# Re-staggered software pipeline of the two-layer graph-attention kernel: Scalar, Vector and Tensor engine step orders and stage lags rearranged

A Trainium2 kernel in raw Bass, reviewed for correctness before it was run.

## The reference

~~~python
import numpy as np
import jax
import jax.numpy as jnp
def _softmax(x, axis=-1):
    return jax.nn.softmax(x, axis=axis)
def _gelu(x):
    return jax.nn.gelu(x, approximate=True)
def _silu(x):
    return jax.nn.silu(x)
def _sigmoid(x):
    return jax.nn.sigmoid(x)
def _layernorm(x, axis=-1, eps=1e-05):
    m = jnp.mean(x, axis=axis, keepdims=True)
    v = jnp.var(x, axis=axis, keepdims=True)
    return (x - m) / jnp.sqrt(v + eps)
def _scatter_add(tgt, idx, src, axis=0):
    return tgt.at[idx].add(src)
def _segment_sum(src, seg, n):
    return jax.ops.segment_sum(src, seg, n)
kernel_name = 'mk_adj_resnorm_d1_adj_r2_26c6dd'
def setup_inputs(seed: int=0):
    np.random.seed(seed)
    _w = jnp.asarray
    def _rec_inputs():
        import jax
        import jax.numpy as jnp
        _gk = jax.random.key(seed)
        x = -1.394e-06 + 0.9999 * jax.random.normal(jax.random.fold_in(_gk, 1), (64, 128, 256), jnp.float32)
        _a = jax.random.bernoulli(jax.random.fold_in(_gk, 2), 0.03125, (64, 128, 128))
        adj = _a.astype(jnp.int32)
        return (x, adj)
    x, adj = _rec_inputs()
    def _L0_gnn_setup():
        import jax, jax.numpy as jnp
        import numpy as np
        NEG_INF = -1000000000.0
        NEG_SLOPE = 0.2
        def gat_layer(x, mask, W, a_src, a_dst, bias, concat):
            B, N, _ = x.shape
            H, F = a_src.shape
            xl = (x @ W).reshape(B, N, H, F)
            asrc = jnp.einsum('bnhf,hf->bnh', xl, a_src)
            adst = jnp.einsum('bnhf,hf->bnh', xl, a_dst)
            e = jax.nn.leaky_relu(asrc[:, :, None, :] + adst[:, None, :, :], NEG_SLOPE)
            e = jnp.where(mask[..., None], e, NEG_INF)
            attn = jax.nn.softmax(e, axis=1)
            out = jnp.einsum('bsdh,bshf->bdhf', attn, xl)
            if concat:
                out = out.reshape(B, N, H * F)
            else:
                out = out.mean(axis=2)
            return out + bias
        key = jax.random.key(seed)
        ks = jax.random.split(key, 10)
        B, N, Din, Fh, H, Dout = (8, 512, 256, 128, 4, 256)
        s = 0.05
        return {'adj': jax.random.randint(ks[0], (B, N, N), 0, 2, dtype=jnp.int32), 'x': jax.random.normal(ks[1], (B, N, Din), dtype=jnp.float32), 'W1': jax.random.normal(ks[2], (Din, H * Fh), dtype=jnp.float32) * s, 'att_src1': jax.random.normal(ks[3], (H, Fh), dtype=jnp.float32) * s, 'att_dst1': jax.random.normal(ks[4], (H, Fh), dtype=jnp.float32) * s, 'b1': jax.random.normal(ks[5], (H * Fh,), dtype=jnp.float32) * s, 'W2': jax.random.normal(ks[6], (H * Fh, Dout), dtype=jnp.float32) * s, 'att_src2': jax.random.normal(ks[7], (1, Dout), dtype=jnp.float32) * s, 'att_dst2': jax.random.normal(ks[8], (1, Dout), dtype=jnp.float32) * s, 'b2': jax.random.normal(ks[9], (Dout,), dtype=jnp.float32) * s}
    _L0_gnn_all = _L0_gnn_setup()
    _L0_gnn_in = {k: v for k, v in _L0_gnn_all.items() if k in ('W1', 'att_src1', 'att_dst1', 'b1', 'W2', 'att_src2', 'att_dst2', 'b2')}
    del _L0_gnn_all
    return {'x': x, 'adj': adj, 'L0_gnn_W1': _L0_gnn_in['W1'], 'L0_gnn_att_src1': _L0_gnn_in['att_src1'], 'L0_gnn_att_dst1': _L0_gnn_in['att_dst1'], 'L0_gnn_b1': _L0_gnn_in['b1'], 'L0_gnn_W2': _L0_gnn_in['W2'], 'L0_gnn_att_src2': _L0_gnn_in['att_src2'], 'L0_gnn_att_dst2': _L0_gnn_in['att_dst2'], 'L0_gnn_b2': _L0_gnn_in['b2']}
def reference(x, adj, L0_gnn_W1, L0_gnn_att_src1, L0_gnn_att_dst1, L0_gnn_b1, L0_gnn_W2, L0_gnn_att_src2, L0_gnn_att_dst2, L0_gnn_b2):
    import jax
    import jax.numpy as jnp
    def _L0_gnn_ref(adj, x, W1, att_src1, att_dst1, b1, W2, att_src2, att_dst2, b2):
        import jax, jax.numpy as jnp
        import numpy as np
        NEG_INF = -1000000000.0
        NEG_SLOPE = 0.2
        def gat_layer(x, mask, W, a_src, a_dst, bias, concat):
            B, N, _ = x.shape
            H, F = a_src.shape
            xl = (x @ W).reshape(B, N, H, F)
            asrc = jnp.einsum('bnhf,hf->bnh', xl, a_src)
            adst = jnp.einsum('bnhf,hf->bnh', xl, a_dst)
            e = jax.nn.leaky_relu(asrc[:, :, None, :] + adst[:, None, :, :], NEG_SLOPE)
            e = jnp.where(mask[..., None], e, NEG_INF)
            attn = jax.nn.softmax(e, axis=1)
            out = jnp.einsum('bsdh,bshf->bdhf', attn, xl)
            if concat:
                out = out.reshape(B, N, H * F)
            else:
                out = out.mean(axis=2)
            return out + bias
        B, N, _ = adj.shape
        mask = (adj > 0) | jnp.eye(N, dtype=bool)[None]
        h = jax.nn.elu(gat_layer(x, mask, W1, att_src1, att_dst1, b1, concat=True))
        h = gat_layer(h, mask, W2, att_src2, att_dst2, b2, concat=False)
        return h
    x = _layernorm(x + _L0_gnn_ref(adj, x, L0_gnn_W1, L0_gnn_att_src1, L0_gnn_att_dst1, L0_gnn_b1, L0_gnn_W2, L0_gnn_att_src2, L0_gnn_att_dst2, L0_gnn_b2), axis=-1)
    return x
_drawn_inputs = setup_inputs
def setup_inputs(seed=0):
    import zlib
    import numpy as np
    out = dict(_drawn_inputs(seed))
    spreads = {}
    factors = {'L0_gnn_att_dst1': 3.336, 'L0_gnn_att_dst2': 5.181}
    for name, (base, spread) in spreads.items():
        noise = np.random.default_rng([zlib.crc32(name.encode()), seed]).standard_normal(out[name].shape)
        drawn = base * np.exp(spread * noise) if base else spread * noise
        out[name] = jnp.asarray(drawn.astype(out[name].dtype))
    for name, factor in factors.items():
        out[name] = (out[name] * factor).astype(out[name].dtype)
    return out
~~~

## The kernel before

This version passed the check below.

~~~python
from contextlib import ExitStack
import concourse.bass as bass
from concourse import mybir
P = 128
ALU = mybir.AluOpType
ACT = mybir.ActivationFunctionType
AX = mybir.AxisListType
F32 = mybir.dt.float32
F32R = mybir.dt.float32r
BF16 = mybir.dt.bfloat16
I32 = mybir.dt.int32
NEG_SLOPE = 0.2
LN_EPS = 1e-5
MASKED = -(2.0 ** 100)
def gat_block_program(nc, x, xT, adj, W1, att_src1, att_dst1, b1, W2, att_src2, att_dst2, b2, out):
    PAIRS, N, PAIR, D = x.shape
    B = PAIRS * PAIR
    H, F = att_src1.shape
    HF = H * F
    DO = W2.shape[1]
    assert N == P and F == P and D % P == 0 and DO == D
    KC = D // P
    HG = 2
    HH = H // HG
    GW = HH * F + 2 * HH
    NS = 2 * H
    SPLIT = 3
    R = SPLIT * NS
    W2C = DO + 2
    RING = 8
    BODY = RING
    LAST = 6
    ctx = ExitStack()
    with ctx:
        def sb(name, shape, dt=F32):
            return ctx.enter_context(nc.sbuf_tensor(name, shape, dt))
        def psum(name, shape, dt=F32):
            return ctx.enter_context(nc.psum_tensor(name, shape, dt))
        def sem(name):
            return ctx.enter_context(nc.semaphore(name))
        w1 = sb("w1", [P, KC, HG, GW])
        w1_hi = sb("w1_hi", [P, KC, HG, GW], F32R)
        w1_lo = sb("w1_lo", [P, KC, HG, GW], F32R)
        w2 = sb("w2", [P, H, W2C])
        w2_hi = sb("w2_hi", [P, H, W2C], F32R)
        w2_lo = sb("w2_lo", [P, H, W2C], F32R)
        bias1 = sb("bias1", [P, HG, GW])
        bias2 = sb("bias2", [P, W2C])
        att1 = sb("att1", [P, 2, HG, HH * F])
        att2 = sb("att2", [P, 2, DO])
        prod1 = sb("prod1", [P, 2, KC, HG, HH * F])
        prod2 = sb("prod2", [P, 2, H, DO])
        b1_all = sb("b1_all", [P, HF])
        b2_all = sb("b2_all", [P, DO])
        ones = sb("ones", [P, P])
        ident = sb("ident", [P, P])
        ident_bf = sb("ident_bf", [P, P], BF16)
        mask_ident = sb("mask_ident", [P, H, P], BF16)
        edge_limit = sb("edge_limit", [P, P])
        row_sel = sb("row_sel", [R, NS])
        sel_src = sb("sel_src", [R, H, P], BF16)
        sel_dst = sb("sel_dst", [R, H, P], BF16)
        minus_half = sb("minus_half", [P, 1])
        ln_eps = sb("ln_eps", [P, 1])
        zeros = sb("zeros", [P, NS])
        minus_one = sb("minus_one", [P, 1])
        x_sb = sb("x_sb", [P, RING, D])
        xT_sb = sb("xT_sb", [P, RING, KC, P])
        adj_sb = sb("adj_sb", [P, RING, P], I32)
        no_edge = sb("no_edge", [P, RING, P], BF16)
        xT_hi = sb("xT_hi", [P, 2, KC, P], F32R)
        xT_lo = sb("xT_lo", [P, 2, KC, P], F32R)
        xl = sb("xl", [P, 4, HG, GW])
        parts = sb("parts", [P, 2, SPLIT, NS], BF16)
        rest = sb("rest", [P, 2, NS])
        score_rows = sb("score_rows", [R, 2, P], BF16)
        score1 = sb("score1", [P, 2, H, P])
        lrelu1 = sb("lrelu1", [P, 2, H, P])
        negmax1 = sb("negmax1", [P, 2, H])
        prob1 = sb("prob1", [P, 2, H, P])
        den1 = sb("den1", [P, 2, H])
        rden1 = sb("rden1", [P, 2, H])
        attn1 = sb("attn1", [P, 2, H, P])
        attn1T = sb("attn1T", [P, 2, H, P])
        expu = sb("expu", [P, 2, H, P])
        hT = sb("hT", [P, 2, H, P])
        hT_hi = sb("hT_hi", [P, 2, H, P], F32R)
        hT_lo = sb("hT_lo", [P, 2, H, P], F32R)
        xl2 = sb("xl2", [P, 2, W2C])
        score2 = sb("score2", [P, 2, P])
        lrelu2 = sb("lrelu2", [P, 2, P])
        negmax2 = sb("negmax2", [P, 2])
        prob2 = sb("prob2", [P, 2, P])
        den2 = sb("den2", [P, 2])
        rden2 = sb("rden2", [P, 2])
        prob2T = sb("prob2T", [P, 2, P])
        resid = sb("resid", [P, 2, D])
        stats = sb("stats", [P, 2, 6])
        meanvar = sb("meanvar", [P, 2, 2])
        vareps = sb("vareps", [P, 2])
        rstd = sb("rstd", [P, 2])
        y_sb = sb("y_sb", [P, 4, D])
        ps_small = psum("ps_small", [P, 512])
        ps_xl = psum("ps_xl", [P, HG, 512])
        ps_z1 = psum("ps_z1", [P, H, P])
        ps_pT = psum("ps_pT", [P, H, P])
        ps_u = psum("ps_u", [P, H, P])
        ps_xl2 = psum("ps_xl2", [P, 512])
        ps_l2 = psum("ps_l2", [P, 512])
        ps_z2 = ps_small[:, 0:P]
        ps_rows = ps_small[0:R, 0:P].bitcast(BF16)[:, 0:P]
        ps_p2T = ps_l2[:, 0:P]
        ps_u2 = ps_l2[:, 0:DO]
        w1_in = sem("w1_in")
        w2_in = sem("w2_in")
        consts_ready = sem("consts_ready")
        prod1_ready = sem("prod1_ready")
        prod2_ready = sem("prod2_ready")
        w1_ready = sem("w1_ready")
        w2_ready = sem("w2_ready")
        colsum_ready = sem("colsum_ready")
        setup_step = sem("setup_step")
        x_in = [sem(f"x_in{k}") for k in range(RING // PAIR)]
        xT_in = [sem(f"xT_in{k}") for k in range(RING // PAIR)]
        adj_in = [sem(f"adj_in{k}") for k in range(RING // PAIR)]
        y_out = [sem(f"y_out{k}") for k in range(2)]
        xl_made = sem("xl_made")
        rows_made = sem("rows_made")
        z1_made = sem("z1_made")
        pT_made = sem("pT_made")
        u_made = sem("u_made")
        xl2_made = sem("xl2_made")
        z2_made = sem("z2_made")
        p2T_made = sem("p2T_made")
        u2_made = sem("u2_made")
        score1_done = sem("score1_done")
        prob1_done = sem("prob1_done")
        attn1T_done = sem("attn1T_done")
        rows_done = sem("rows_done")
        expu_done = sem("expu_done")
        h_hi_done = sem("h_hi_done")
        score2_done = sem("score2_done")
        prob2_done = sem("prob2_done")
        prob2T_done = sem("prob2T_done")
        mask_done = sem("mask_done")
        x_hi_done = sem("x_hi_done")
        xl_done = sem("xl_done")
        lrelu1_done = sem("lrelu1_done")
        lrelu2_done = sem("lrelu2_done")
        max1_done = sem("max1_done")
        rden1_done = sem("rden1_done")
        hT_done = sem("hT_done")
        xl2_done = sem("xl2_done")
        max2_done = sem("max2_done")
        rden2_done = sem("rden2_done")
        resid_done = sem("resid_done")
        stats_done = sem("stats_done")
        meanvar_done = sem("meanvar_done")
        y_done = sem("y_done")
        hi_done = sem("hi_done")
        rest_done = sem("rest_done")
        mid_done = sem("mid_done")
        parts_done = sem("parts_done")
        attn1_done = sem("attn1_done")
        x_lo_done = sem("x_lo_done")
        h_lo_done = sem("h_lo_done")
        vareps_done = sem("vareps_done")
        rstd_done = sem("rstd_done")
        STEPS = B + LAST
        LOOP0 = LAST + 4
        LOOPS = (B - 2 * PAIR - LOOP0) // BODY
        LOOP1 = LOOP0 + LOOPS * BODY
        def run_steps(eng, step):
            for t in range(LOOP0):
                step(0, t)
            with eng.Fori(0, LOOPS, 1) as i:
                for k in range(LOOP0, LOOP0 + BODY):
                    step(i, k)
            for t in range(LOOP1, STEPS):
                step(0, t)
        def live(t, lag):
            return not isinstance(t, int) or 0 <= t - lag < B
        def begun(t, lag):
            return not isinstance(t, int) or t >= lag
        block = ctx.enter_context(nc.Block())
        @block.sync
        def _(sp):
            def pair_of(ap, q):
                if isinstance(q, int):
                    return ap[q]
                return ap[bass.ds(q, 1)].rearrange("q n k d -> (q n) k d")
            def load_xT(q, k):
                slot = k % (RING // PAIR)
                if k * PAIR >= RING:
                    sp.wait_ge(x_lo_done, q * PAIR + PAIR - RING)
                sp.dma_start(xT_sb[:, slot * PAIR:slot * PAIR + PAIR].rearrange("p g c n -> p g (c n)"),
                             pair_of(xT, q)).then_inc(xT_in[slot], 16)
            def load_adj(q, k):
                slot = k % (RING // PAIR)
                if k * PAIR >= RING:
                    sp.wait_ge(mask_done, q + 1 - RING // PAIR)
                sp.dma_start(adj_sb[:, slot * PAIR:slot * PAIR + PAIR, :], pair_of(adj, q)).then_inc(adj_in[slot], 16)
            def load_x(q, k):
                slot = k % (RING // PAIR)
                if k * PAIR >= RING:
                    sp.wait_ge(resid_done, q * PAIR + PAIR - RING)
                sp.dma_start(x_sb[:, slot * PAIR:slot * PAIR + PAIR, :], pair_of(x, q)).then_inc(x_in[slot], 16)
            def step(i, k):
                t = BODY * i + k
                q = BODY // PAIR * i
                if k % PAIR == 0 and live(t, -2 * PAIR):
                    load_xT(q + k // PAIR + 2, k // PAIR + 2)
                    load_adj(q + k // PAIR + 2, k // PAIR + 2)
                if k % PAIR == 0 and live(t, 0):
                    load_x(q + k // PAIR, k // PAIR)
                if (k - LAST) % PAIR == PAIR - 1 and live(t, LAST):
                    slot = (k - LAST) // PAIR % 2
                    sp.wait_ge(y_done, t - LAST + 1)
                    sp.dma_start(pair_of(out, q + (k - LAST) // PAIR),
                                 y_sb[:, slot * PAIR:slot * PAIR + PAIR, :]).then_inc(y_out[slot], 16)
            load_xT(0, 0)
            for c in range(KC):
                sp.dma_start(w1[:, c, :, 0:HH * F],
                             W1[c * P:(c + 1) * P, :].rearrange("p (j n) -> p j n", j=HG)).then_inc(w1_in, 16)
            load_adj(0, 0)
            load_xT(1, 1)
            load_adj(1, 1)
            run_steps(sp, step)
            for s in y_out:
                sp.wait_ge(s, 16 * (PAIRS // 2))
        @block.gpsimd
        def _(pool):
            nc.gpsimd.memset(ones[:], 1.0).then_inc(consts_ready, 1)
            nc.gpsimd.memset(edge_limit[:], 0.0).then_inc(consts_ready, 1)
            pool.wait_ge(consts_ready, 2)
            nc.gpsimd.affine_select(out=ident[:], in_=ones[:], compare_op=ALU.is_equal, fill=0.0, base=0,
                                    pattern=[[-1, P]], channel_multiplier=1).then_inc(consts_ready, 1)
            nc.gpsimd.affine_select(out=edge_limit[:], in_=edge_limit[:], compare_op=ALU.not_equal, fill=-3e38, base=0,
                                    pattern=[[-1, P]], channel_multiplier=1).then_inc(consts_ready, 1)
            nc.gpsimd.memset(bias1[:], 0.0).then_inc(consts_ready, 1)
            nc.gpsimd.memset(minus_half[:], -0.5).then_inc(consts_ready, 1)
            nc.gpsimd.memset(minus_one[:], -1.0).then_inc(consts_ready, 1)
            nc.gpsimd.memset(ln_eps[:], LN_EPS).then_inc(consts_ready, 1)
            nc.gpsimd.memset(zeros[:], 0.0).then_inc(consts_ready, 1)
            pool.wait_ge(w1_in, 16 * 5)
            for c in range(KC):
                nc.gpsimd.tensor_tensor(prod1[:, 1, c], w1[:, c, :, 0:HH * F], att1[:, 1], ALU.mult).then_inc(prod1_ready, 1)
            def split_x(i, k):
                t = BODY * i + k
                if begun(t, 2):
                    pool.wait_ge(xl_made, t - 1)
                pool.wait_ge(x_hi_done, t + 1)
                nc.gpsimd.tensor_tensor(xT_lo[:, k % 2], xT_sb[:, k % RING], xT_hi[:, k % 2].bitcast(F32),
                                        ALU.subtract).then_inc(x_lo_done, 1)
            def step(i, k):
                t = BODY * i + k
                if live(t, 0):
                    src = xl[:, k % 4, :, HH * F:GW]
                    b = k % 2
                    hi, mid, lo = (parts[:, b, p, :].rearrange("p (j c) -> p j c", j=HG) for p in range(SPLIT))
                    no_shift = zeros[:].rearrange("p (j c) -> p j c", j=HG)
                    rst = rest[:, b, :].rearrange("p (j c) -> p j c", j=HG)
                    pool.wait_ge(xl_done, t + 1)
                    if begun(t, 2):
                        pool.wait_ge(rows_made, t - 1)
                    nc.gpsimd.tensor_tensor(hi, src, no_shift, ALU.add).then_inc(hi_done, 1)
                    pool.wait_ge(hi_done, t + 1)
                    nc.gpsimd.tensor_tensor(rst, src, hi, ALU.subtract).then_inc(rest_done, 1)
                    pool.wait_ge(rest_done, t + 1)
                    nc.gpsimd.tensor_tensor(mid, rst, no_shift, ALU.add).then_inc(mid_done, 1)
                    pool.wait_ge(mid_done, t + 1)
                    nc.gpsimd.tensor_tensor(lo, rst, mid, ALU.subtract).then_inc(parts_done, 1)
                if live(t, 1):
                    b = (k - 1) % 2
                    pool.wait_ge(rden1_done, t)
                    if begun(t, 3):
                        pool.wait_ge(pT_made, t - 2)
                    nc.gpsimd.tensor_tensor(attn1[:, b], prob1[:, b],
                                            rden1[:, b, :].unsqueeze(2).broadcast_to([P, H, P]),
                                            ALU.mult).then_inc(attn1_done, 1)
                if live(t, -1):
                    split_x(i, k + 1)
                if t_is(t, 0):
                    layer2_products()
                if live(t, 2):
                    b = (k - 2) % 2
                    if begun(t, 4):
                        pool.wait_ge(xl2_made, t - 3)
                    pool.wait_ge(h_hi_done, t - 1)
                    nc.gpsimd.tensor_tensor(hT_lo[:, b], hT[:, b], hT_hi[:, b].bitcast(F32), ALU.subtract).then_inc(h_lo_done, 1)
                if live(t, 5):
                    b = (k - 5) % 2
                    pool.wait_ge(meanvar_done, t - 4)
                    nc.gpsimd.tensor_tensor(vareps[:, b:b + 1], meanvar[:, b, 1:2], ln_eps[:], ALU.add).then_inc(vareps_done, 1)
                    pool.wait_ge(vareps_done, t - 4)
                    if begun(t, 7):
                        pool.wait_ge(y_done, t - 6)
                    nc.gpsimd.tensor_tensor(rstd[:, b:b + 1], vareps[:, b:b + 1], minus_half[:],
                                            ALU.pow).then_inc(rstd_done, 1)
            def layer2_products():
                pool.wait_ge(w2_in, 16 * 4)
                for s in range(2):
                    nc.gpsimd.tensor_tensor(prod2[:, s], w2[:, :, 0:DO], att2[:, s, :].unsqueeze(1).broadcast_to([P, H, DO]),
                                            ALU.mult).then_inc(prod2_ready, 1)
            split_x(0, 0)
            run_steps(pool, step)
        @block.scalar
        def _(act):
            act.dma_start(att1[:, 0], att_src1.rearrange("h f -> (h f)").partition_broadcast(P)).then_inc(w1_in, 16)
            act.dma_start(att1[:, 1], att_dst1.rearrange("h f -> (h f)").partition_broadcast(P)).then_inc(w1_in, 16)
            act.dma_start(b1_all[:], b1.partition_broadcast(P)).then_inc(w1_in, 16)
            act.dma_start(w2[:, :, 0:DO], W2.rearrange("(h p) n -> p h n", p=P)).then_inc(w2_in, 16)
            act.dma_start(att2[:, 0, :], att_src2.rearrange("h f -> (h f)").partition_broadcast(P)).then_inc(w2_in, 16)
            act.dma_start(att2[:, 1, :], att_dst2.rearrange("h f -> (h f)").partition_broadcast(P)).then_inc(w2_in, 16)
            act.dma_start(b2_all[:], b2.partition_broadcast(P)).then_inc(w2_in, 16)
            act.wait_ge(consts_ready, 9)
            def step(i, k):
                t = BODY * i + k
                if live(t, 2):
                    b = (k - 2) % 2
                    act.wait_ge(pT_made, t - 1)
                    if begun(t, 4):
                        act.wait_ge(u_made, t - 3)
                    nc.scalar.copy(attn1T[:, b], ps_pT[:, :, :]).then_inc(attn1T_done, 1)
                if live(t, 4):
                    b = (k - 4) % 2
                    act.wait_ge(z2_made, t - 3)
                    if begun(t, 6):
                        act.wait_ge(lrelu2_done, t - 5)
                    nc.scalar.activation(score2[:, b], ps_z2, ACT.Identity, bias=xl2[:, b, DO + 1:DO + 2]).then_inc(score2_done, 1)
                if live(t, 1):
                    b = (k - 1) % 2
                    act.wait_ge(max1_done, t)
                    if begun(t, 3):
                        act.wait_ge(attn1_done, t - 2)
                    for h in range(H):
                        last = nc.scalar.activation(prob1[:, b, h], lrelu1[:, b, h], ACT.Exp, bias=negmax1[:, b, h:h + 1],
                                                    accum_out=den1[:, b, h:h + 1])
                    last.then_inc(prob1_done, 1)
                if live(t, 4):
                    b = (k - 4) % 2
                    act.wait_ge(max2_done, t - 3)
                    if begun(t, 6):
                        act.wait_ge(p2T_made, t - 5)
                        act.wait_ge(rden2_done, t - 5)
                    nc.scalar.activation(prob2[:, b], lrelu2[:, b], ACT.Exp, bias=negmax2[:, b:b + 1],
                                         accum_out=den2[:, b:b + 1]).then_inc(prob2_done, 1)
                if live(t, 2):
                    b = (k - 2) % 2
                    act.wait_ge(u_made, t - 1)
                    if begun(t, 4):
                        act.wait_ge(hT_done, t - 3)
                    nc.scalar.activation(expu[:, b], ps_u[:, :, :], ACT.Exp, bias=minus_one[:, 0:1]).then_inc(expu_done, 1)
                if live(t, 0):
                    b = k % 2
                    act.wait_ge(rows_made, t + 1)
                    if begun(t, 2):
                        act.wait_ge(z1_made, t - 1)
                    nc.scalar.copy(score_rows[:, b], ps_rows).then_inc(rows_done, 1)
                if live(t, 4):
                    b = (k - 4) % 2
                    act.wait_ge(p2T_made, t - 3)
                    if begun(t, 6):
                        act.wait_ge(u2_made, t - 5)
                    nc.scalar.copy(prob2T[:, b], ps_p2T).then_inc(prob2T_done, 1)
                if live(t, 2):
                    b = (k - 2) % 2
                    act.wait_ge(hT_done, t - 1)
                    if begun(t, 4):
                        act.wait_ge(xl2_made, t - 3)
                    nc.scalar.copy(hT_hi[:, b], hT[:, b]).then_inc(h_hi_done, 1)
                if live(t, 0):
                    b = k % 2
                    act.wait_ge(z1_made, t + 1)
                    if begun(t, 2):
                        act.wait_ge(lrelu1_done, t - 1)
                    nc.scalar.copy(score1[:, b], ps_z1[:, :, :]).then_inc(score1_done, 1)
            run_steps(act, step)
        @block.vector
        def _(dve):
            done = [0]
            def settle(last):
                done[0] += 1
                last.then_inc(setup_step, 1)
                dve.wait_ge(setup_step, done[0])
            def high_x(i, k):
                t = BODY * i + k
                dve.wait_ge(xT_in[k // PAIR % (RING // PAIR)], 16 * (i + k // RING + 1))
                if begun(t, 2):
                    dve.wait_ge(xl_made, t - 1)
                nc.vector.tensor_copy(xT_hi[:, k % 2], xT_sb[:, k % RING]).then_inc(x_hi_done, 1)
            def layer2_weights():
                dve.wait_ge(prod2_ready, 2)
                nc.vector.tensor_reduce(w2[:, :, DO:DO + 1], prod2[:, 0], AX.X, ALU.add)
                settle(nc.vector.tensor_reduce(w2[:, :, DO + 1:DO + 2], prod2[:, 1], AX.X, ALU.add))
                settle(nc.vector.tensor_copy(w2_hi[:], w2[:]))
                nc.vector.tensor_tensor(w2_lo[:], w2[:], w2_hi[:].bitcast(F32), ALU.subtract).then_inc(w2_ready, 1)
            def layer2_bias():
                dve.wait_ge(colsum_ready, 1)
                nc.vector.tensor_tensor(bias2[:, 0:DO], b2_all[:], ps_xl2[:, 0:DO], ALU.subtract)
                settle(nc.vector.tensor_scalar(bias2[:, DO:W2C], ps_xl2[:, DO:W2C], -1.0, None, ALU.mult))
            def step(i, k):
                t = BODY * i + k
                if live(t, 1):
                    b = (k - 1) % 2
                    dve.wait_ge(score1_done, t)
                    if begun(t, 3):
                        dve.wait_ge(prob1_done, t - 2)
                    nc.vector.scalar_tensor_tensor(lrelu1[:, b], score1[:, b], NEG_SLOPE, ps_z1[:, :, :], ALU.mult,
                                                   ALU.max).then_inc(lrelu1_done, 1)
                    dve.wait_ge(lrelu1_done, t)
                    nc.vector.tensor_reduce(negmax1[:, b], lrelu1[:, b], AX.X, ALU.max, negate=True).then_inc(max1_done, 1)
                if live(t, 4):
                    b = (k - 4) % 2
                    dve.wait_ge(score2_done, t - 3)
                    if begun(t, 6):
                        dve.wait_ge(prob2_done, t - 5)
                    nc.vector.scalar_tensor_tensor(lrelu2[:, b], score2[:, b], NEG_SLOPE, score2[:, b], ALU.mult,
                                                   ALU.max).then_inc(lrelu2_done, 1)
                if live(t, 0):
                    dve.wait_ge(xl_made, t + 1)
                    if begun(t, 4):
                        dve.wait_ge(u_made, t - 3)
                    nc.vector.tensor_tensor(xl[:, k % 4], ps_xl[:, :, 0:GW], bias1[:], ALU.add).then_inc(xl_done, 1)
                if live(t, 4):
                    b = (k - 4) % 2
                    dve.wait_ge(lrelu2_done, t - 3)
                    nc.vector.tensor_reduce(negmax2[:, b:b + 1], lrelu2[:, b], AX.X, ALU.max, negate=True).then_inc(max2_done, 1)
                if live(t, -1):
                    high_x(i, k + 1)
                if live(t, 1):
                    b = (k - 1) % 2
                    dve.wait_ge(prob1_done, t)
                    if begun(t, 3):
                        dve.wait_ge(attn1_done, t - 2)
                    nc.vector.reciprocal(rden1[:, b], den1[:, b]).then_inc(rden1_done, 1)
                if live(t, 5):
                    b = (k - 5) % 2
                    dve.wait_ge(x_in[(k - 5) // PAIR % (RING // PAIR)], 16 * (i + (k - 5) // RING + 1))
                    dve.wait_ge(rden2_done, t - 4)
                    dve.wait_ge(u2_made, t - 4)
                    if begun(t, 7):
                        dve.wait_ge(y_done, t - 6)
                    nc.vector.scalar_tensor_tensor(resid[:, b], ps_u2, rden2[:, b:b + 1], x_sb[:, (k - 5) % RING],
                                                   ALU.mult, ALU.add).then_inc(resid_done, 1)
                    dve.wait_ge(resid_done, t - 4)
                    nc.vector.bn_stats(stats[:, b], resid[:, b]).then_inc(stats_done, 1)
                if live(t, 4):
                    b = (k - 4) % 2
                    dve.wait_ge(prob2_done, t - 3)
                    nc.vector.reciprocal(rden2[:, b:b + 1], den2[:, b:b + 1]).then_inc(rden2_done, 1)
                if t_is(t, 2):
                    layer2_bias()
                if live(t, 5):
                    dve.wait_ge(stats_done, t - 4)
                if live(t, 3):
                    b = (k - 3) % 2
                    dve.wait_ge(xl2_made, t - 2)
                    if begun(t, 5):
                        dve.wait_ge(u2_made, t - 4)
                    nc.vector.tensor_tensor(xl2[:, b], ps_xl2[:, 0:W2C], bias2[:], ALU.add).then_inc(xl2_done, 1)
                if live(t, 5):
                    b = (k - 5) % 2
                    nc.vector.bn_aggr(meanvar[:, b], stats[:, b]).then_inc(meanvar_done, 1)
                if live(t, 2):
                    b = (k - 2) % 2
                    dve.wait_ge(expu_done, t - 1)
                    if begun(t, 4):
                        dve.wait_ge(h_lo_done, t - 3)
                    nc.vector.scalar_tensor_tensor(hT[:, b], expu[:, b], 1.0, ps_u[:, :, :], ALU.min, ALU.max).then_inc(hT_done, 1)
                if k % PAIR == 1 and live(t, -1):
                    make_masks(i, k + 1)
                if live(t, 6):
                    b, slot = (k - 6) % 2, (k - 6) % 4
                    dve.wait_ge(rstd_done, t - 5)
                    if begun(t, 10):
                        dve.wait_ge(y_out[slot // PAIR], 16 * (BODY // 4 * i + (k - 6) // 4))
                    nc.vector.tensor_scalar(y_sb[:, slot, :], resid[:, b, :], meanvar[:, b, 0:1], rstd[:, b:b + 1],
                                            ALU.subtract, ALU.mult).then_inc(y_done, 1)
                if t_is(t, 1):
                    layer2_weights()
            def make_masks(i, k):
                t = BODY * i + k
                slot = k % RING
                dve.wait_ge(adj_in[slot // PAIR], 16 * (i + k // RING + 1))
                if begun(t, RING):
                    dve.wait_ge(z2_made, t + PAIR - RING)
                nc.vector.tensor_tensor(no_edge[:, slot:slot + PAIR, :], adj_sb[:, slot:slot + PAIR, :],
                                        edge_limit[:].unsqueeze(1).broadcast_to([P, PAIR, P]), ALU.is_le).then_inc(mask_done, 1)
            dve.wait_ge(consts_ready, 9)
            nc.vector.tensor_copy(ident_bf[:], ident[:])
            nc.vector.tensor_scalar(mask_ident[:], ident[:].unsqueeze(1).broadcast_to([P, H, P]), MASKED, None, ALU.mult)
            settle(nc.vector.tensor_reduce(row_sel[:], ident[0:R, 0:R].rearrange("r (p c) -> r c p", c=NS), AX.X, ALU.add))
            chosen = row_sel[:].rearrange("r (j s h) -> r j s h", j=HG, s=2)
            for s, sel in ((0, sel_src), (1, sel_dst)):
                for j in range(HG):
                    nc.vector.tensor_copy(sel[:, j * HH:(j + 1) * HH, :], chosen[:, j, s, :].unsqueeze(2).broadcast_to([R, HH, P]))
            high_x(0, 0)
            make_masks(0, 0)
            dve.wait_ge(w1_in, 16 * 5)
            for c in range(KC):
                last = nc.vector.tensor_tensor(prod1[:, 0, c], w1[:, c, :, 0:HH * F], att1[:, 0], ALU.mult)
            settle(last)
            dve.wait_ge(prod1_ready, KC)
            for s in range(2):
                for c in range(KC):
                    last = nc.vector.tensor_reduce(w1[:, c, :, HH * F + s * HH:HH * F + (s + 1) * HH],
                                                   prod1[:, s, c].rearrange("p j (h f) -> p j h f", f=F), AX.X, ALU.add)
            settle(last)
            settle(nc.vector.tensor_copy(w1_hi[:], w1[:]))
            nc.vector.tensor_tensor(w1_lo[:], w1[:], w1_hi[:].bitcast(F32), ALU.subtract).then_inc(w1_ready, 1)
            settle(nc.vector.tensor_scalar(bias1[:, :, 0:HH * F], b1_all[:].rearrange("p (j n) -> p j n", j=HG), 1.0, None,
                                           ALU.add))
            run_steps(dve, step)
        @block.tensor
        def _(pe):
            def step(i, k):
                t = BODY * i + k
                if live(t, 0):
                    pe.wait_ge(x_lo_done, t + 1)
                    if begun(t, 1):
                        pe.wait_ge(xl_done, t)
                    for j in range(HG):
                        for c in range(KC):
                            x_hi, x_lo, w_hi, w_lo = xT_hi[:, k % 2, c, :], xT_lo[:, k % 2, c, :], w1_hi[:, c, j, :], w1_lo[:, c, j, :]
                            nc.tensor.matmul(ps_xl[:, j, 0:GW], x_hi, w_hi, start=(c == 0), stop=False)
                            nc.tensor.matmul(ps_xl[:, j, 0:GW], x_hi, w_lo, start=False, stop=False)
                            last = nc.tensor.matmul(ps_xl[:, j, 0:GW], x_lo, w_hi, start=False, stop=(c == KC - 1))
                    last.then_inc(xl_made, 1)
                if live(t, 2):
                    b = (k - 2) % 2
                    pe.wait_ge(attn1T_done, t - 1)
                    if begun(t, 3):
                        pe.wait_ge(hT_done, t - 2)
                    for h in range(H):
                        j, hh = h // HH, h % HH
                        last = nc.tensor.matmul(ps_u[:, h, :], xl[:, (k - 2) % 4, j, hh * F:(hh + 1) * F], attn1T[:, b, h],
                                                start=True, stop=True)
                    last.then_inc(u_made, 1)
                if live(t, 3):
                    b = (k - 3) % 2
                    pe.wait_ge(h_lo_done, t - 2)
                    if begun(t, 4):
                        pe.wait_ge(xl2_done, t - 3)
                    for h in range(H):
                        h_hi, h_lo, w_hi, w_lo = hT_hi[:, b, h], hT_lo[:, b, h], w2_hi[:, h, :], w2_lo[:, h, :]
                        nc.tensor.matmul(ps_xl2[:, 0:W2C], h_hi, w_hi, start=(h == 0), stop=False)
                        nc.tensor.matmul(ps_xl2[:, 0:W2C], h_hi, w_lo, start=False, stop=False)
                        last = nc.tensor.matmul(ps_xl2[:, 0:W2C], h_lo, w_hi, start=False, stop=(h == H - 1))
                    last.then_inc(xl2_made, 1)
                if live(t, 0):
                    pe.wait_ge(parts_done, t + 1)
                    if begun(t, 4):
                        pe.wait_ge(score2_done, t - 3)
                    nc.tensor.transpose(ps_rows, parts[:, k % 2].rearrange("p a b -> p (a b)"), ident_bf[:]).then_inc(rows_made, 1)
                if live(t, 4):
                    b = (k - 4) % 2
                    pe.wait_ge(prob2_done, t - 3)
                    if begun(t, 5):
                        pe.wait_ge(resid_done, t - 4)
                    nc.tensor.transpose(ps_p2T, prob2[:, b], ident[:]).then_inc(p2T_made, 1)
                if live(t, 0):
                    b = k % 2
                    pe.wait_ge(mask_done, BODY // PAIR * i + k // PAIR + 1)
                    pe.wait_ge(rows_done, t + 1)
                    if begun(t, 1):
                        pe.wait_ge(lrelu1_done, t)
                    z = ps_z1[:].rearrange("p h d -> p (h d)")
                    nc.tensor.matmul(z, no_edge[:, k % RING], mask_ident[:].rearrange("p h d -> p (h d)"), start=True, stop=False)
                    nc.tensor.matmul(z, score_rows[:, b], sel_dst[:].rearrange("p h d -> p (h d)"), start=False, stop=False)
                    for h in range(H):
                        last = nc.tensor.matmul(ps_z1[:, h, :], sel_src[:, h], score_rows[:, b], start=False, stop=(h == H - 1))
                    last.then_inc(z1_made, 1)
                if live(t, 4):
                    b = (k - 4) % 2
                    pe.wait_ge(prob2T_done, t - 3)
                    nc.tensor.matmul(ps_u2, prob2T[:, b], xl2[:, b, 0:DO], start=True, stop=True).then_inc(u2_made, 1)
                if live(t, 1):
                    b = (k - 1) % 2
                    pe.wait_ge(attn1_done, t)
                    if begun(t, 2):
                        pe.wait_ge(attn1T_done, t - 1)
                    for h in range(H):
                        last = nc.tensor.transpose(ps_pT[:, h, :], attn1[:, b, h], ident[:])
                    last.then_inc(pT_made, 1)
                if live(t, 3):
                    b = (k - 3) % 2
                    pe.wait_ge(xl2_done, t - 2)
                    if begun(t, 3) and live(t, 0):
                        pe.wait_ge(rows_done, t + 1)
                    if begun(t, 4):
                        pe.wait_ge(score2_done, t - 3)
                    nc.tensor.matmul(ps_z2, no_edge[:, (k - 3) % RING], mask_ident[:, 0, :], start=True, stop=False)
                    nc.tensor.matmul(ps_z2, xl2[:, b, DO:DO + 1].broadcast_to([P, P]), ident[:],
                                     start=False, stop=True).then_inc(z2_made, 1)
                if t_is(t, 1):
                    layer2_column_sums()
            def layer2_column_sums():
                pe.wait_ge(w2_ready, 1)
                for h in range(H):
                    last = nc.tensor.matmul(ps_xl2[:, 0:W2C], ones[:], w2[:, h, :], start=(h == 0), stop=(h == H - 1))
                last.then_inc(colsum_ready, 1)
            pe.wait_ge(consts_ready, 9)
            pe.wait_ge(w1_ready, 1)
            run_steps(pe, step)
def t_is(t, number):
    return isinstance(t, int) and t == number
_WEIGHTS = ['L0_gnn_W1', 'L0_gnn_att_src1', 'L0_gnn_att_dst1', 'L0_gnn_b1', 'L0_gnn_W2', 'L0_gnn_att_src2',
            'L0_gnn_att_dst2', 'L0_gnn_b2']
def kernel(**inputs):
    import numpy as _np
    import concourse.bacc as _bacc
    from concourse import mybir as _mybir
    from concourse.bass_utils import run_bass_kernel_spmd as _run
    nc = _bacc.Bacc("TRN2", target_bir_lowering=False, num_devices=1)
    x, adj = _np.asarray(inputs['x']), _np.asarray(inputs['adj'])
    B, N, D = x.shape
    laid = {
        'x': x.reshape(B // 2, 2, N, D).transpose(0, 2, 1, 3),
        'xT': x.reshape(B // 2, 2, N, D // P, P).transpose(0, 4, 1, 3, 2).reshape(B // 2, P, 2, -1),
        'adj': adj.reshape(B // 2, 2, N, N).transpose(0, 2, 1, 3),
    }
    for name in _WEIGHTS:
        laid[name] = _np.asarray(inputs[name])
    arrays, args = {}, []
    for name, a in laid.items():
        a = _np.ascontiguousarray(a)
        arrays[f"in_{name}_dram"] = a
        args.append(nc.dram_tensor(f"in_{name}_dram", a.shape, _mybir.dt.from_np(a.dtype), kind="ExternalInput").ap())
    args.append(nc.dram_tensor("out_0_dram", (B // 2, N, 2, D), _mybir.dt.float32, kind="ExternalOutput").ap())
    gat_block_program(nc, *args)
    r = _run(nc, [arrays], core_ids=[0])
    return r.results[0]["out_0_dram"].transpose(0, 2, 1, 3).reshape(B, N, D)
~~~

## The change

The change shortens the software pipeline's critical path. The Scalar and Vector work on first-layer scores, first-layer softmax, attention transposes and second-layer scores moves to the end of the step that produces its input, one step earlier than before. On the Vector engine the `hT` activation moves ahead of the second-layer evacuation, so the next layer's operands are split sooner. On the Tensor engine the last head of the second-layer product is issued after the `prob2` transpose, so the accumulation fills time that would otherwise go to waiting.

~~~diff
--- before.py
+++ after.py
@@ -315,29 +315,8 @@
             act.dma_start(b2_all[:], b2.partition_broadcast(P)).then_inc(w2_in, 16)
             act.wait_ge(consts_ready, 9)
             def step(i, k):
                 t = BODY * i + k
-                if live(t, 2):
-                    b = (k - 2) % 2
-                    act.wait_ge(pT_made, t - 1)
-                    if begun(t, 4):
-                        act.wait_ge(u_made, t - 3)
-                    nc.scalar.copy(attn1T[:, b], ps_pT[:, :, :]).then_inc(attn1T_done, 1)
-                if live(t, 4):
-                    b = (k - 4) % 2
-                    act.wait_ge(z2_made, t - 3)
-                    if begun(t, 6):
-                        act.wait_ge(lrelu2_done, t - 5)
-                    nc.scalar.activation(score2[:, b], ps_z2, ACT.Identity, bias=xl2[:, b, DO + 1:DO + 2]).then_inc(score2_done, 1)
-                if live(t, 1):
-                    b = (k - 1) % 2
-                    act.wait_ge(max1_done, t)
-                    if begun(t, 3):
-                        act.wait_ge(attn1_done, t - 2)
-                    for h in range(H):
-                        last = nc.scalar.activation(prob1[:, b, h], lrelu1[:, b, h], ACT.Exp, bias=negmax1[:, b, h:h + 1],
-                                                    accum_out=den1[:, b, h:h + 1])
-                    last.then_inc(prob1_done, 1)
                 if live(t, 4):
                     b = (k - 4) % 2
                     act.wait_ge(max2_done, t - 3)
                     if begun(t, 6):
@@ -362,20 +341,41 @@
                     act.wait_ge(p2T_made, t - 3)
                     if begun(t, 6):
                         act.wait_ge(u2_made, t - 5)
                     nc.scalar.copy(prob2T[:, b], ps_p2T).then_inc(prob2T_done, 1)
-                if live(t, 2):
-                    b = (k - 2) % 2
-                    act.wait_ge(hT_done, t - 1)
-                    if begun(t, 4):
-                        act.wait_ge(xl2_made, t - 3)
-                    nc.scalar.copy(hT_hi[:, b], hT[:, b]).then_inc(h_hi_done, 1)
                 if live(t, 0):
                     b = k % 2
                     act.wait_ge(z1_made, t + 1)
                     if begun(t, 2):
                         act.wait_ge(lrelu1_done, t - 1)
                     nc.scalar.copy(score1[:, b], ps_z1[:, :, :]).then_inc(score1_done, 1)
+                if live(t, 2):
+                    b = (k - 2) % 2
+                    act.wait_ge(hT_done, t - 1)
+                    if begun(t, 4):
+                        act.wait_ge(xl2_made, t - 3)
+                    nc.scalar.copy(hT_hi[:, b], hT[:, b]).then_inc(h_hi_done, 1)
+                if live(t, 1):
+                    b = (k - 1) % 2
+                    act.wait_ge(pT_made, t)
+                    if begun(t, 3):
+                        act.wait_ge(u_made, t - 2)
+                    nc.scalar.copy(attn1T[:, b], ps_pT[:, :, :]).then_inc(attn1T_done, 1)
+                if live(t, 3):
+                    b = (k - 3) % 2
+                    act.wait_ge(z2_made, t - 2)
+                    if begun(t, 5):
+                        act.wait_ge(lrelu2_done, t - 4)
+                    nc.scalar.activation(score2[:, b], ps_z2, ACT.Identity, bias=xl2[:, b, DO + 1:DO + 2]).then_inc(score2_done, 1)
+                if live(t, 0):
+                    b = k % 2
+                    act.wait_ge(max1_done, t + 1)
+                    if begun(t, 2):
+                        act.wait_ge(attn1_done, t - 1)
+                    for h in range(H):
+                        last = nc.scalar.activation(prob1[:, b, h], lrelu1[:, b, h], ACT.Exp, bias=negmax1[:, b, h:h + 1],
+                                                    accum_out=den1[:, b, h:h + 1])
+                    last.then_inc(prob1_done, 1)
             run_steps(act, step)
         @block.vector
         def _(dve):
             done = [0]
@@ -400,33 +400,13 @@
                 nc.vector.tensor_tensor(bias2[:, 0:DO], b2_all[:], ps_xl2[:, 0:DO], ALU.subtract)
                 settle(nc.vector.tensor_scalar(bias2[:, DO:W2C], ps_xl2[:, DO:W2C], -1.0, None, ALU.mult))
             def step(i, k):
                 t = BODY * i + k
-                if live(t, 1):
-                    b = (k - 1) % 2
-                    dve.wait_ge(score1_done, t)
-                    if begun(t, 3):
-                        dve.wait_ge(prob1_done, t - 2)
-                    nc.vector.scalar_tensor_tensor(lrelu1[:, b], score1[:, b], NEG_SLOPE, ps_z1[:, :, :], ALU.mult,
-                                                   ALU.max).then_inc(lrelu1_done, 1)
-                    dve.wait_ge(lrelu1_done, t)
-                    nc.vector.tensor_reduce(negmax1[:, b], lrelu1[:, b], AX.X, ALU.max, negate=True).then_inc(max1_done, 1)
-                if live(t, 4):
-                    b = (k - 4) % 2
-                    dve.wait_ge(score2_done, t - 3)
-                    if begun(t, 6):
-                        dve.wait_ge(prob2_done, t - 5)
-                    nc.vector.scalar_tensor_tensor(lrelu2[:, b], score2[:, b], NEG_SLOPE, score2[:, b], ALU.mult,
-                                                   ALU.max).then_inc(lrelu2_done, 1)
                 if live(t, 0):
                     dve.wait_ge(xl_made, t + 1)
                     if begun(t, 4):
                         dve.wait_ge(u_made, t - 3)
                     nc.vector.tensor_tensor(xl[:, k % 4], ps_xl[:, :, 0:GW], bias1[:], ALU.add).then_inc(xl_done, 1)
-                if live(t, 4):
-                    b = (k - 4) % 2
-                    dve.wait_ge(lrelu2_done, t - 3)
-                    nc.vector.tensor_reduce(negmax2[:, b:b + 1], lrelu2[:, b], AX.X, ALU.max, negate=True).then_inc(max2_done, 1)
                 if live(t, -1):
                     high_x(i, k + 1)
                 if live(t, 1):
                     b = (k - 1) % 2
@@ -448,8 +428,14 @@
                 if live(t, 4):
                     b = (k - 4) % 2
                     dve.wait_ge(prob2_done, t - 3)
                     nc.vector.reciprocal(rden2[:, b:b + 1], den2[:, b:b + 1]).then_inc(rden2_done, 1)
+                if live(t, 2):
+                    b = (k - 2) % 2
+                    dve.wait_ge(expu_done, t - 1)
+                    if begun(t, 4):
+                        dve.wait_ge(h_lo_done, t - 3)
+                    nc.vector.scalar_tensor_tensor(hT[:, b], expu[:, b], 1.0, ps_u[:, :, :], ALU.min, ALU.max).then_inc(hT_done, 1)
                 if t_is(t, 2):
                     layer2_bias()
                 if live(t, 5):
                     dve.wait_ge(stats_done, t - 4)
@@ -461,23 +447,37 @@
                     nc.vector.tensor_tensor(xl2[:, b], ps_xl2[:, 0:W2C], bias2[:], ALU.add).then_inc(xl2_done, 1)
                 if live(t, 5):
                     b = (k - 5) % 2
                     nc.vector.bn_aggr(meanvar[:, b], stats[:, b]).then_inc(meanvar_done, 1)
-                if live(t, 2):
-                    b = (k - 2) % 2
-                    dve.wait_ge(expu_done, t - 1)
-                    if begun(t, 4):
-                        dve.wait_ge(h_lo_done, t - 3)
-                    nc.vector.scalar_tensor_tensor(hT[:, b], expu[:, b], 1.0, ps_u[:, :, :], ALU.min, ALU.max).then_inc(hT_done, 1)
                 if k % PAIR == 1 and live(t, -1):
                     make_masks(i, k + 1)
+                if live(t, 0):
+                    b = k % 2
+                    dve.wait_ge(score1_done, t + 1)
+                    if begun(t, 2):
+                        dve.wait_ge(prob1_done, t - 1)
+                    nc.vector.scalar_tensor_tensor(lrelu1[:, b], score1[:, b], NEG_SLOPE, ps_z1[:, :, :], ALU.mult,
+                                                   ALU.max).then_inc(lrelu1_done, 1)
+                    dve.wait_ge(lrelu1_done, t + 1)
+                    nc.vector.tensor_reduce(negmax1[:, b], lrelu1[:, b], AX.X, ALU.max, negate=True).then_inc(max1_done, 1)
+                if live(t, 3):
+                    b = (k - 3) % 2
+                    dve.wait_ge(score2_done, t - 2)
+                    if begun(t, 5):
+                        dve.wait_ge(prob2_done, t - 4)
+                    nc.vector.scalar_tensor_tensor(lrelu2[:, b], score2[:, b], NEG_SLOPE, score2[:, b], ALU.mult,
+                                                   ALU.max).then_inc(lrelu2_done, 1)
                 if live(t, 6):
                     b, slot = (k - 6) % 2, (k - 6) % 4
                     dve.wait_ge(rstd_done, t - 5)
                     if begun(t, 10):
                         dve.wait_ge(y_out[slot // PAIR], 16 * (BODY // 4 * i + (k - 6) // 4))
                     nc.vector.tensor_scalar(y_sb[:, slot, :], resid[:, b, :], meanvar[:, b, 0:1], rstd[:, b:b + 1],
                                             ALU.subtract, ALU.mult).then_inc(y_done, 1)
+                if live(t, 3):
+                    b = (k - 3) % 2
+                    dve.wait_ge(lrelu2_done, t - 2)
+                    nc.vector.tensor_reduce(negmax2[:, b:b + 1], lrelu2[:, b], AX.X, ALU.max, negate=True).then_inc(max2_done, 1)
                 if t_is(t, 1):
                     layer2_weights()
             def make_masks(i, k):
                 t = BODY * i + k
@@ -537,18 +537,13 @@
                         last = nc.tensor.matmul(ps_u[:, h, :], xl[:, (k - 2) % 4, j, hh * F:(hh + 1) * F], attn1T[:, b, h],
                                                 start=True, stop=True)
                     last.then_inc(u_made, 1)
                 if live(t, 3):
-                    b = (k - 3) % 2
                     pe.wait_ge(h_lo_done, t - 2)
                     if begun(t, 4):
                         pe.wait_ge(xl2_done, t - 3)
-                    for h in range(H):
-                        h_hi, h_lo, w_hi, w_lo = hT_hi[:, b, h], hT_lo[:, b, h], w2_hi[:, h, :], w2_lo[:, h, :]
-                        nc.tensor.matmul(ps_xl2[:, 0:W2C], h_hi, w_hi, start=(h == 0), stop=False)
-                        nc.tensor.matmul(ps_xl2[:, 0:W2C], h_hi, w_lo, start=False, stop=False)
-                        last = nc.tensor.matmul(ps_xl2[:, 0:W2C], h_lo, w_hi, start=False, stop=(h == H - 1))
-                    last.then_inc(xl2_made, 1)
+                    for h in range(H - 1):
+                        product2((k - 3) % 2, h)
                 if live(t, 0):
                     pe.wait_ge(parts_done, t + 1)
                     if begun(t, 4):
                         pe.wait_ge(score2_done, t - 3)
@@ -558,8 +553,10 @@
                     pe.wait_ge(prob2_done, t - 3)
                     if begun(t, 5):
                         pe.wait_ge(resid_done, t - 4)
                     nc.tensor.transpose(ps_p2T, prob2[:, b], ident[:]).then_inc(p2T_made, 1)
+                if live(t, 3):
+                    product2((k - 3) % 2, H - 1).then_inc(xl2_made, 1)
                 if live(t, 0):
                     b = k % 2
                     pe.wait_ge(mask_done, BODY // PAIR * i + k // PAIR + 1)
                     pe.wait_ge(rows_done, t + 1)
@@ -594,8 +591,13 @@
                     nc.tensor.matmul(ps_z2, xl2[:, b, DO:DO + 1].broadcast_to([P, P]), ident[:],
                                      start=False, stop=True).then_inc(z2_made, 1)
                 if t_is(t, 1):
                     layer2_column_sums()
+            def product2(b, h):
+                h_hi, h_lo, w_hi, w_lo = hT_hi[:, b, h], hT_lo[:, b, h], w2_hi[:, h, :], w2_lo[:, h, :]
+                nc.tensor.matmul(ps_xl2[:, 0:W2C], h_hi, w_hi, start=(h == 0), stop=False)
+                nc.tensor.matmul(ps_xl2[:, 0:W2C], h_hi, w_lo, start=False, stop=False)
+                return nc.tensor.matmul(ps_xl2[:, 0:W2C], h_lo, w_hi, start=False, stop=(h == H - 1))
             def layer2_column_sums():
                 pe.wait_ge(w2_ready, 1)
                 for h in range(H):
                     last = nc.tensor.matmul(ps_xl2[:, 0:W2C], ones[:], w2[:, h, :], start=(h == 0), stop=(h == H - 1))
~~~

## The check

The check is the build for the chip, then a run in the instruction-level simulator with its race detector on. The run must end, and the outputs must be finite and agree with the reference within bounds. The ways it can end:

A. it passes
B. a data race: two accesses to the same memory (SBUF, PSUM or DRAM) that nothing orders, a PSUM bank conflict among them
C. a semaphore race: a wait that different increments can meet, or an increment or clear that is not ordered with a wait and can change what the wait sees
D. deadlock or hang: instructions wait on each other for ever, whether the build finds the cycle, the simulator stops, or the run times out
E. NaN or inf turns up in an output or on the way
F. wrong values: finite, but they differ from the reference by more than the check allows
G. a read of memory that was never written or still holds another tile's data, or an access out of bounds
H. the build refuses the kernel: no space, an operand or instruction that the hardware rules do not allow, or a check of the builder such as low-precision accumulation
I. the chip stops the program with an error

## The review, before the run

Notation: step t, batch number in brackets. A lag-L stage at step t brings its semaphore to t-L+1.

**Deadlock.** One steady step was walked with the new lags.
- PE `xl` leads to DVE `xl`, Pool `parts`, the PE rows transpose, ACT `score_rows`, PE `z1`, ACT `score1`, DVE `lrelu1`/`negmax1`, then ACT `prob1`.
- ACT's `score2` waits for `z2_made`. That needs DVE's `xl2`, which stands before `lrelu1` on DVE, so there is no cycle.
- The `prob2` transpose waits for `resid_done` at t-4, made in the same step. That `resid` needs only step t-1 results plus DVE's `xl`, `high_x` and `rden1`.
- `max2_done` for `prob2` now comes from step t-1.
- At steps 1 and 2, `layer2_weights` needs the Pool products from step 0, and `layer2_bias` needs the column sums that end PE step 1. Both are met.

**Steady-state reuse, found safe:**
- `ps_z1`: the next write waits for `lrelu1_done` t, and `lrelu1` waits for the ACT copy.
- `ps_small`: rows wait for `score2_done` t-3 (now made at step t-1), and `z2` waits for `rows_done` t+1.
- `ps_pT`: waits for `attn1T_done` t-1. `attn1T` waits for `u_made` t-2, the batch two back in that half.
- `ps_l2`: waits for `resid_done` and `prob2T_done`.
- `prob1`, `lrelu1`, `negmax1`, `score2`, `lrelu2` and `negmax2`: every guard moved by exactly one with its stage.
- `xl2[b]`: `u2_made` t-4 covers the old matmul. It also covers the ACT bias read, because `prob2T` of step t-1 follows `score2` of step t-2 on ACT.
- `hT`, `hT_hi` and `hT_lo`: `h_lo_done` and `xl2_made` still cover the batch two back.
- Splitting `product2` keeps one accumulation group in `ps_xl2`. The transposes in between use other banks.

**Loop counts.** B = 64, LOOP0 = 10, LOOPS = 6, LOOP1 = 58 and STEPS = 70. Each per-batch stage runs 64 times, and the looped `y_out` and input thresholds did not change.

**Least trustworthy: `ps_xl2` around the one-off bias.** Three accesses matter:
- PE writes the column sums at step 1.
- DVE reads them in `layer2_bias()` at step 2.
- PE overwrites the bank at step 3 with `product2(0, 0)`, `start=True`.

The overwrite has the guard `if begun(t, 4): pe.wait_ge(xl2_done, t - 3)`, which is off at t = 3. The only wait directly before it is `pe.wait_ge(h_lo_done, t - 2)`, that is, `h_lo_done >= 1`.

That value comes from Pool after `h_hi_done >= 1`. ACT makes that after `hT_done >= 1`, and DVE's `hT` at step 2 makes that. In the old order `layer2_bias()` preceded `hT` in the same DVE step, so `hT_done >= 1` meant the bias reads were finished. The new order puts `hT` before `if t_is(t, 2): layer2_bias()`, so that chain stops one stage short of the reads.

The other waits on PE's path to step 3 were searched for a replacement:
- `xl_done >= 3` is DVE's first work of step 2.
- `x_lo_done >= 4` goes back to `high_x(3)`, also before the bias.
- `attn1T_done >= 2` follows ACT's `hT_hi`, so it reaches DVE's `hT` and no further.
- `attn1_done >= 2` reaches `rden1` of step 2.
- `lrelu1_done >= 2` is DVE step 1. `lrelu1_done >= 3`, which would cover the bias, is awaited only at `z1` of step 3, after the overwrite.
- `setup_step`, which the bias increments through `settle`, is awaited only by DVE.

Nothing therefore orders DVE's reads of `ps_xl2[:, 0:DO]` and `ps_xl2[:, DO:W2C]` before PE's write. In time the reads probably come first, since the write trails an ACT copy and a Pool subtract. The values would then be right, but an ordering-based detector would still report the pair. The Trainium skill's PSUM page also says two engines on one bank and quadrant collide rather than being arbitrated.

**Numerics and legality.** Operands, dtypes and formulas are unchanged. Every double-buffer index was moved along with its lag.

Chances: A 0.14, B 0.78, C 0.02, D 0.02, E 0.01, F 0.01, G 0.01, H 0.01, I 0.00

Forecast: B

## The result

The version failed with a data race.

~~~text
PsumBankConflict: PSUM bank conflict (core 0): PE WRITE(ps_xl2) and the earlier DVE READ(ps_xl2) both use PSUM bank 6, partitions 0-31, and nothing orders them: the earlier instruction is DVE instruction #38 and engine PE is only synchronized with DVE instructions through #36. Two engines may not access one 2048-byte PSUM bank within the same 32-partition quadrant at the same time, reads included and whether or not their bytes overlap (here partitions 0-127 on DVE and 0-127 on PE): the bank is one single-ported RAM per partition and the hardware does not arbitrate. On trn2 the NEFF runs to completion and NRT reports TRAINIUM_NC_ERROR_TYPE_PSUM_COLLISION (NRT_EXEC_COMPLETED_WITH_ERR, code 1004), a colliding read can return corrupted data and a colliding Activation or DVE write is mostly dropped; measured for every pairing of a PE write, an Activation read or write and a DVE read or write in one block, clean across quadrants and across banks. Order the two with a semaphore wait, or put them on different banks. (neuron-cc's scheduler fences such pairs, in a pass concourse does not run; Tile serializes the accesses to each PSUM bank.)
Prior Instruction I-1696 : DVE TensorScalarPtr out=[dt.float32@bias2_set+256:[[258, 128], [1, 2]]] in=[dt.float32@ps_xl2_set+256:[[512, 128], [1, 2]], -1] op0=AluOpType.mult reverse0=False op1=AluOpType.bypass reverse1=False apply_transpose=False is_tensor_scalar_addr=False is_scalar_tensor_tensor=False is_tensor_tensor_scan=False negate_second_output=False  update:S[setup_step]++1
Current Instruction I-2790 :  PE Matmult wait:S[h_lo_done]>=1 out=[dt.float32@ps_xl2_set:[[512, 128], [1, 258]]] in=[dt.float32r@w2_hi_set:[[1032, 128], [1, 258]], dt.float32r@hT_hi_set:[[1024, 128], [1, 128]]] start_tensor_calc=True stop_tensor_calc=False tile_size=(128, 128) tile_position=(0, 0) 
~~~

## The repair

A later version passed the same check. Against the failing version:

~~~diff
--- before.py
+++ after.py
@@ -118,6 +118,7 @@
         prod2_ready = sem("prod2_ready")
         w1_ready = sem("w1_ready")
         w2_ready = sem("w2_ready")
+        bias2_ready = sem("bias2_ready")
         colsum_ready = sem("colsum_ready")
         setup_step = sem("setup_step")
         x_in = [sem(f"x_in{k}") for k in range(RING // PAIR)]
@@ -397,8 +398,9 @@
                 nc.vector.tensor_tensor(w2_lo[:], w2[:], w2_hi[:].bitcast(F32), ALU.subtract).then_inc(w2_ready, 1)
             def layer2_bias():
                 dve.wait_ge(colsum_ready, 1)
-                nc.vector.tensor_tensor(bias2[:, 0:DO], b2_all[:], ps_xl2[:, 0:DO], ALU.subtract)
-                settle(nc.vector.tensor_scalar(bias2[:, DO:W2C], ps_xl2[:, DO:W2C], -1.0, None, ALU.mult))
+                nc.vector.tensor_tensor(bias2[:, 0:DO], b2_all[:], ps_xl2[:, 0:DO], ALU.subtract).then_inc(bias2_ready, 1)
+                nc.vector.tensor_scalar(bias2[:, DO:W2C], ps_xl2[:, DO:W2C], -1.0, None, ALU.mult).then_inc(bias2_ready, 1)
+                dve.wait_ge(bias2_ready, 2)
             def step(i, k):
                 t = BODY * i + k
                 if live(t, 0):
@@ -537,6 +539,8 @@
                         last = nc.tensor.matmul(ps_u[:, h, :], xl[:, (k - 2) % 4, j, hh * F:(hh + 1) * F], attn1T[:, b, h],
                                                 start=True, stop=True)
                     last.then_inc(u_made, 1)
+                if t_is(t, 3):
+                    pe.wait_ge(bias2_ready, 2)
                 if live(t, 3):
                     pe.wait_ge(h_lo_done, t - 2)
                     if begun(t, 4):
~~~

## Which parts matter

Each of these was run through the same check:

- only the part of the repair at lines 121 to 121 (from `colsum_ready = sem("colsum_ready")`) of the failing version: failed with a data race, as before
- the repair without its part at lines 400 to 401 (from `nc.vector.tensor_tensor(bias2[:, 0:DO], b2_all[:], ps_xl2[:, 0:DO], AL`) of the failing version: deadlocked ("DeadlockException: Deadlock detected! / simulate(): machine quiescent with 8 timeline(s) still parked — deadlock: /   core 0 I-1714: parked on SemWait { wait: SyncWait { sync_type: semaphore, id: 129, ant_name: Some("xl2_made"), wait_mode: sem_ge_imm, wait_value: Some(1), wait_reg: None }, receive_overhead_ns: 7 }")
- the repair without its part at lines 540 to 540 (from `if live(t, 3):`) of the failing version: failed with a data race, as before

## Why

The fault is an ordering that existed only through the place of one Vector instruction, and the change moved that instruction.

`ps_xl2` has a one-off use during start-up:
- PE writes the column sums at the end of step 1.
- DVE reads them in `layer2_bias()` at step 2.
- PE overwrites the bank at step 3 with the first matmul of `product2`, h = 0, `start=True`.

At t = 3 the guard `if begun(t, 4): pe.wait_ge(xl2_done, t - 3)` is off. The wait that remains directly before the write is `pe.wait_ge(h_lo_done, t - 2)`, the `wait:S[h_lo_done]>=1` in the tool's PE instruction. That value comes from Pool after `h_hi_done` >= 1, which ACT makes after `hT_done` >= 1, which DVE's `hT` makes at step 2.

Before the change, DVE ran `layer2_bias()` and its `settle` earlier in step 2 than `hT`, so this chain covered the reads. The change puts `hT` before `if t_is(t, 2): layer2_bias()`, so the chain now ends one instruction before them.

Counting DVE instructions from 1, without waits, gives the tool's numbers:
- Set-up is #1 to #18.
- Step 0 is #19 to #22 (`xl`, `high_x`, `lrelu1`, `negmax1`).
- Step 1 is #23 to #32: six step instructions, including one mask, then four in `layer2_weights`.
- Step 2 is `xl` #33, `high_x` #34, `rden1` #35, `hT` #36, then the two bias reads #37 and #38.

PE is "only synchronized with DVE instructions through #36", which is `hT`. The named read, #38, is the `tensor_scalar` over `ps_xl2[:, DO:W2C]`. Read #37 is uncovered in the same way. `setup_step`, incremented by #38, is awaited only by DVE.

The repair has two working parts. Both bias instructions now carry `.then_inc(bias2_ready, 1)`, and at t = 3 PE executes `pe.wait_ge(bias2_ready, 2)` before the overwrite. This is a cure, because the write cannot start until both reads have signalled. One wait is enough: from t = 4 the `xl2_done` guard covers `xl2`, which follows the bias on DVE.

The runs of parts confirm that both sides are needed:
- Without the PE wait, the same race returned.
- With only the declaration `bias2_ready = sem("bias2_ready")`, the same race returned.
- Without the DVE increments, the kernel deadlocked. In PE's step 3, `pe.wait_ge(bias2_ready, 2)` stands before the `product2` calls and before `.then_inc(xl2_made, 1)`. Nothing increments `bias2_ready`, so PE stops there, and the printed waiter for `xl2_made` >= 1 parks behind it.

`dve.wait_ge(bias2_ready, 2)` replaces DVE's own `settle` wait, so that later DVE reads of `bias2` are ordered. It does not order PE.

The repaired version keeps the other moved Scalar, Vector and Tensor stages and the split product, and it passes, so they are not at fault.

The evidence leaves some points open. Putting `hT` back after `layer2_bias()`, or incrementing only on the second read, was not run. The engine of the printed parked instruction I-1714 is not named.

## On a chip

It could do harm: the Trainium skill's page on PSUM says the hardware does not arbitrate between two engines on one bank and quadrant, so an overlap ends with status 1004 and colliding reads return wrong data, and a bad `bias2` would reach every batch. Whether the accesses overlap in time is not shown: the reads directly follow `hT`, while the write also waits for an ACT copy and a Pool subtract, so it may usually come later.

## The review in hindsight

The review was right in both cause and letter. The deciding step was to look at start-up separately from the steady state. It found that the `xl2_done` guard is off at t = 3, followed `h_lo_done >= 1` back to DVE's `hT`, and compared the place of `hT` with `layer2_bias()` in the old and new order: "so that chain stops one stage short of the reads". The tool's #36 against #38 is that same gap.

It then closed off alternatives by valuing PE's other waits, which made the claim firm. That list has small gaps. PE's waits in step 2 on `parts_done`, `rows_done` and `mask_done` are not in it, and they reach no further than DVE's `xl`, #33. PE also waits directly on `hT_done` at step 3, in `if begun(t, 3): pe.wait_ge(hT_done, t - 2)`, and the review does not list it. That wait reaches only `hT`, #36, so the conclusion stands.

The statement that the reads probably come first in time remains untested.

## What to carry to other kernels

When instructions are reordered inside one engine's step, list what each semaphore increment used to cover through the work placed before it, and check that every waiter on that semaphore still gets what it relied on. Check the start-up steps separately: a guard such as `begun(t, 4)` can be off exactly when a one-off use of a PSUM bank needs it. When a bank is borrowed once, check that its next writer waits, directly or through a chain, for something that the borrowing reads, or a later compute instruction of their engine, have signalled; the runs above show that in this repair neither the increments nor the wait works without the other.
